# End of the expert loop: row additions moved into the loop, final scatter waits taken from the routing counts, and output stores redistributed over the engines

A Trainium2 kernel in raw Bass, reviewed for correctness before it was run.

## The reference

~~~python
import numpy as np
import jax
import jax.numpy as jnp
def _softmax(x, axis=-1):
    return jax.nn.softmax(x, axis=axis)
def _gelu(x):
    return jax.nn.gelu(x, approximate=True)
def _silu(x):
    return jax.nn.silu(x)
def _sigmoid(x):
    return jax.nn.sigmoid(x)
def _layernorm(x, axis=-1, eps=1e-05):
    m = jnp.mean(x, axis=axis, keepdims=True)
    v = jnp.var(x, axis=axis, keepdims=True)
    return (x - m) / jnp.sqrt(v + eps)
def _scatter_add(tgt, idx, src, axis=0):
    return tgt.at[idx].add(src)
def _segment_sum(src, seg, n):
    return jax.ops.segment_sum(src, seg, n)
kernel_name = 'mk_prb_d1_jaxref_r8_3d9be5'
def setup_inputs(seed: int=0):
    np.random.seed(seed)
    _w = jnp.asarray
    def _L0_attn_setup():
        import jax, jax.numpy as jnp
        import numpy as np
        HEADS = 16
        key = jax.random.key(seed)
        k1, k2, k3, k4 = jax.random.split(key, 4)
        C, T, E = (8, 512, 128)
        D = E // HEADS
        x = jax.random.normal(k1, (C, T, E), dtype=jnp.float32)
        Wq = jax.random.normal(k2, (D, D), dtype=jnp.float32) * (1.0 / np.sqrt(D))
        Wk = jax.random.normal(k3, (D, D), dtype=jnp.float32) * (1.0 / np.sqrt(D))
        Wv = jax.random.normal(k4, (D, D), dtype=jnp.float32) * (1.0 / np.sqrt(D))
        return {'x': x, 'Wq': Wq, 'Wk': Wk, 'Wv': Wv}
    _L0_attn_in = _L0_attn_setup()
    def _L0_ffn_setup():
        import jax, jax.numpy as jnp
        import numpy as np
        DIM = 128
        INTER = 176
        N_EXPERTS = 16
        TOPK = 2
        N_SHARED = 2
        SHARED_INTER = N_SHARED * INTER
        ROUTE_SCALE = 1.0
        key = jax.random.key(seed)
        ks = jax.random.split(key, 16)
        s = 0.02
        return {'x': jax.random.normal(ks[0], (2, 256, DIM), dtype=jnp.float32), 'gate_w': jax.random.normal(ks[1], (DIM, N_EXPERTS), dtype=jnp.float32) * s, 'gate_b': jnp.zeros((N_EXPERTS,), dtype=jnp.float32), 'w1': jax.random.normal(ks[2], (N_EXPERTS, DIM, INTER), dtype=jnp.float32) * s, 'b1': jnp.zeros((N_EXPERTS, INTER), dtype=jnp.float32), 'w3': jax.random.normal(ks[3], (N_EXPERTS, DIM, INTER), dtype=jnp.float32) * s, 'b3': jnp.zeros((N_EXPERTS, INTER), dtype=jnp.float32), 'w2': jax.random.normal(ks[4], (N_EXPERTS, INTER, DIM), dtype=jnp.float32) * s, 'b2': jnp.zeros((N_EXPERTS, DIM), dtype=jnp.float32), 'sw1': jax.random.normal(ks[5], (DIM, SHARED_INTER), dtype=jnp.float32) * s, 'sb1': jax.random.normal(ks[6], (SHARED_INTER,), dtype=jnp.float32) * s, 'sw3': jax.random.normal(ks[7], (DIM, SHARED_INTER), dtype=jnp.float32) * s, 'sb3': jax.random.normal(ks[8], (SHARED_INTER,), dtype=jnp.float32) * s, 'sw2': jax.random.normal(ks[9], (SHARED_INTER, DIM), dtype=jnp.float32) * s, 'sb2': jax.random.normal(ks[10], (DIM,), dtype=jnp.float32) * s}
    _L0_ffn_in = _L0_ffn_setup()
    _d = {'L0_attn_x': _L0_attn_in['x'], 'L0_attn_Wq': _L0_attn_in['Wq'], 'L0_attn_Wk': _L0_attn_in['Wk'], 'L0_attn_Wv': _L0_attn_in['Wv'], 'L0_ffn_gate_w': _L0_ffn_in['gate_w'], 'L0_ffn_gate_b': _L0_ffn_in['gate_b'], 'L0_ffn_w1': _L0_ffn_in['w1'], 'L0_ffn_b1': _L0_ffn_in['b1'], 'L0_ffn_w3': _L0_ffn_in['w3'], 'L0_ffn_b3': _L0_ffn_in['b3'], 'L0_ffn_w2': _L0_ffn_in['w2'], 'L0_ffn_b2': _L0_ffn_in['b2'], 'L0_ffn_sw1': _L0_ffn_in['sw1'], 'L0_ffn_sb1': _L0_ffn_in['sb1'], 'L0_ffn_sw3': _L0_ffn_in['sw3'], 'L0_ffn_sb3': _L0_ffn_in['sb3'], 'L0_ffn_sw2': _L0_ffn_in['sw2'], 'L0_ffn_sb2': _L0_ffn_in['sb2']}
    _x0 = _d['L0_attn_x']
    _d['L0_attn_x'] = jax.random.normal(jax.random.fold_in(jax.random.key(seed), 1), (16, 256, 128), dtype=_x0.dtype)
    del _x0
    return _d
def reference(L0_attn_x, L0_attn_Wq, L0_attn_Wk, L0_attn_Wv, L0_ffn_gate_w, L0_ffn_gate_b, L0_ffn_w1, L0_ffn_b1, L0_ffn_w3, L0_ffn_b3, L0_ffn_w2, L0_ffn_b2, L0_ffn_sw1, L0_ffn_sb1, L0_ffn_sw3, L0_ffn_sb3, L0_ffn_sw2, L0_ffn_sb2):
    def _L0_attn_ref(x, Wq, Wk, Wv):
        import jax, jax.numpy as jnp
        import numpy as np
        HEADS = 16
        C, T, E = x.shape
        H = HEADS
        D = E // H
        xr = x.reshape(C, T, H, D)
        q = jnp.einsum('cthd,ed->cthe', xr, Wq)
        k = jnp.einsum('cthd,ed->cthe', xr, Wk)
        v = jnp.einsum('cthd,ed->cthe', xr, Wv)
        diag_scores = jnp.einsum('cthd,cthd->cth', q, k) / jnp.sqrt(jnp.asarray(E, x.dtype))
        probs = jax.nn.softmax(diag_scores, axis=0)
        vsum = v.sum(axis=1)
        attn = probs[..., None] * vsum[:, None, :, :]
        return attn.reshape(C, T, E)
    def _L0_ffn_ref(x, gate_w, gate_b, w1, b1, w3, b3, w2, b2, sw1, sb1, sw3, sb3, sw2, sb2):
        import jax, jax.numpy as jnp
        import numpy as np
        DIM = 128
        INTER = 176
        N_EXPERTS = 16
        TOPK = 2
        N_SHARED = 2
        SHARED_INTER = N_SHARED * INTER
        ROUTE_SCALE = 1.0
        shape = x.shape
        xf = x.reshape(-1, DIM)
        logits = xf @ gate_w + gate_b
        scores = jax.nn.softmax(logits.astype(jnp.float32), axis=-1)
        top_vals, top_idx = jax.lax.top_k(scores, TOPK)
        weights = (top_vals * ROUTE_SCALE).astype(x.dtype)
        cw = (jax.nn.one_hot(top_idx, N_EXPERTS, dtype=x.dtype) * weights[..., None]).sum(axis=1)
        h = jnp.einsum('td,edh->teh', xf, w1) + b1
        g = jnp.einsum('td,edh->teh', xf, w3) + b3
        a = jax.nn.silu(h) * g
        y = jnp.einsum('teh,ehd,te->td', a, w2, cw) + cw @ b2
        z = jax.nn.silu(xf @ sw1 + sb1) * (xf @ sw3 + sb3) @ sw2 + sb2
        return (y + z).reshape(shape)
    x = L0_attn_x
    xn = _layernorm(x, axis=-1)
    x = x + _L0_attn_ref(xn, L0_attn_Wq, L0_attn_Wk, L0_attn_Wv) + _L0_ffn_ref(xn, L0_ffn_gate_w, L0_ffn_gate_b, L0_ffn_w1, L0_ffn_b1, L0_ffn_w3, L0_ffn_b3, L0_ffn_w2, L0_ffn_b2, L0_ffn_sw1, L0_ffn_sb1, L0_ffn_sw3, L0_ffn_sb3, L0_ffn_sw2, L0_ffn_sb2)
    return x
_drawn_inputs = setup_inputs
def setup_inputs(seed=0):
    import zlib
    import numpy as np
    out = dict(_drawn_inputs(seed))
    spreads = {'L0_ffn_gate_b': (0.0, 0.8),
     'L0_ffn_b1': (0.0, 0.8),
     'L0_ffn_b3': (0.0, 0.8),
     'L0_ffn_b2': (0.0, 0.8)}
    factors = {'L0_ffn_gate_w': 7.468,
     'L0_ffn_w1': 8.0,
     'L0_ffn_w3': 8.0,
     'L0_ffn_w2': 8.0,
     'L0_ffn_sw1': 8.0,
     'L0_ffn_sb1': 8.0,
     'L0_ffn_sw3': 8.0,
     'L0_ffn_sb3': 8.0,
     'L0_ffn_sw2': 8.0,
     'L0_ffn_sb2': 18.143}
    for name, (base, spread) in spreads.items():
        noise = np.random.default_rng([zlib.crc32(name.encode()), seed]).standard_normal(out[name].shape)
        drawn = base * np.exp(spread * noise) if base else spread * noise
        out[name] = jnp.asarray(drawn.astype(out[name].dtype))
    for name, factor in factors.items():
        out[name] = (out[name] * factor).astype(out[name].dtype)
    return out
~~~

## The kernel before

This version passed the check below.

Parts that the change does not touch are left out, as marked.

~~~python
import concourse.bass as bass
from concourse import mybir
from contextlib import ExitStack
ALU = mybir.AluOpType
ACT = mybir.ActivationFunctionType
AX = mybir.AxisListType
F32 = mybir.dt.float32
F32R = mybir.dt.float32r
BF16 = mybir.dt.bfloat16
I32 = mybir.dt.int32
U32 = mybir.dt.uint32
P = 128
C, T = 16, 256
N = C * T
NT = N // P
GT = 4
NG = NT // GT
GW = GT * P
QT = 2 * GT
POOLED = (4, 5)
HT = NT // 2
H, D = 16, 8
NE, F = 16, 176
FH = F // 2
FP = 96
SP3 = 112
F2 = 2 * F
SF = 352
SCH = [(0, 128), (128, 128), (256, 96)]
NB = len(SCH)
NS = (2 * N + NE * (P - 1)) // P
UN = 12
HELD = 4
ROW = P + 16
TOK, CWT = P + 1, P + 2
RS = N // P + 1
ND = NS - 2 * N // P
NSL = NE * RS + ND
NZ = NE + ND
CL, NC = 2, NT // 2
YX = 8
DONE = (HT, HT + 8, HT + 12, HT + 14, NT)
LV = len(DONE) + 1
TAIL = tuple((c, 2) for c in range(0, C - 2, 2)) + ((C - 2, 1), (C - 1, 1))
TAIL_PE = (0, 1)
TAIL_DVE = (2, 3, 4, 5, 6, 7, 8)
TAIL_OUT = (2, 3, 0, 1, 6)
TAIL_SP = (4, 5, 7, 8)
COVER = tuple((2 * t * P + NE * (P - 1)) // P for t in DONE)
FETCH = {59: 0, 61: 1, 63: 2, 65: 3, 74: 4, 76: 5}
LOOPED = 60
NW = 11
KEPT = 4
RAW = 8
WP = P - 1
EARLY = ((2, 3), (5, 6))
EG = 7
G_BANK = (4, 7)
PACE_UP = {0: 4, 1: 5, 4: 6, 14: 8, 18: 9, 20: 10, 23: 11, 25: 12, 27: 13, 42: 16, 43: 17, 48: 18, 49: 19, 54: 20, 56: 21, 58: 22, 59: 23, 62: 24}
PACE_Y = {12: 1, 17: 2, 22: 3, 28: 4, 29: 5, 34: 6, 35: 7, 37: 8}
PACE_W = {21: 1, 24: 2, 26: 3, 31: 4, 40: 5, 44: 6, 50: 7, 53: 8, 57: 9, 60: 10}
PACE_Z = {10: 1, 16: 2, 39: 4, 46: 5, 52: 6}
EPS = 1e-5
BIG = 3.0e38
WQ = NE * F2 // NW
NBIAS = NE * F2
K_ID, K_BLK, K_U, K_ONE = 0, 128, 256, 384
K_REV = 512
K_SLOT = K_REV + NE
K_EOFF = K_SLOT + 1
K_TOK = K_EOFF + NE
K_TOK2 = K_TOK + NT
K_PAD = K_TOK2 + NT
K_FOLD = K_PAD + NZ
K_RND = K_FOLD + P
K_STEP = K_RND + LV * NE
K_GW = K_STEP + LV * NE
K_GB = K_GW + NE
K_SB = K_GB + NE
K_HL = K_SB + 2 * NB
KW = K_HL + NE
WARM = 9
NY = 2 * N + NZ * P
class Chain:
    def __init__(self, eng, sem):
        self.eng, self.sem, self.base, self.n = eng, sem, 0, 0
    def did(self, ins):
        ins.then_inc(self.sem, 1)
        self.n += 1
    def sync(self, ins=None):
        if ins is not None:
            self.did(ins)
        self.eng.wait_ge(self.sem, self.base + self.n)
    def turn(self, start, it, per):
        self.base, self.n = start + it * per, 0
    def after(self, total):
        self.base, self.n = 0, total
def build(nc, d):
    ctx = ExitStack()
    with ctx:
        def sb(name, shape, dt=F32):
            return ctx.enter_context(nc.sbuf_tensor(name, shape, dt))
        def sem(name):
            return ctx.enter_context(nc.semaphore(name))
        xslot = nc.dram_tensor("xslot", (NSL * P, ROW), F32).ap()
        ydram = nc.dram_tensor("ydram", (NY, P), F32).ap()
        vdram = nc.dram_tensor("vdram", (1, C * P), F32).ap()
        bdram = nc.dram_tensor("bdram", (2, NBIAS), F32).ap()
# ... lines 109 to 111 left out
        X = sb("X", [P, NT, P])
        XR = sb("XR", [P, NT, ROW])
# ... lines 114 to 148 left out
        keep = gate[:, 7, 0:NE * HT].rearrange("p (e t) -> p e t", t=HT)
        Vb = gate[:, 0:4].rearrange("p k w -> p (k w)").rearrange("p (c e) -> p c e", c=C)
        sm = sb("sm", [P, 8, NT])
        se = gate[:, 6, 0:3 * LV * NE].rearrange("p (k w) -> p k w", k=3)
        mxa = sb("mxa", [P, 2 * H])
        ntl = sb("ntl", [P, LV * NE], I32)
        idx = sb("idx", [P, 2, NT], I32)
        ge = gate[0:NS, 5, 0:3 * LV * NE].rearrange("p (k w) -> p k w", k=3)
        sz = sb("sz", [P, LV * NE])
        slf = sb("slf", [NS, 2])
        emi = sb("emi", [2, NS], I32)
        padr = sb("padr", [1, NE], I32)
        sS = sb("sS", [P, 2, NB, GW])
        sG = w13l[:].bitcast(F32)[:, 0:2 * NB * GW].rearrange("p (b c w) -> p b c w", b=2, c=NB)
        vS = sb("vS", [C, P])
        def landing(c, w):
            flat, n = (XR[:].rearrange("p t r -> p (t r)"), c) if c < YX else (xnT, c - YX)
            return flat[:, n * 2 * CL * P:(n + w) * 2 * CL * P].rearrange("p (t k e) -> p t k e", k=2, e=P)
        RX = fw[:, 0:UN * ROW].rearrange("p (u r) -> p u r", r=ROW)
        prod_w = prod[:].rearrange("p b w -> p (b w)")
        sg = prod_w[:, 2 * P:2 * P + 2 * F].rearrange("p (b w) -> p b w", b=2)
        ra = prod_w[:, 2 * P + 2 * F:2 * P + 4 * F].rearrange("p (b w) -> p b w", b=2)
        Wk = fw[:, UN * ROW:UN * ROW + (UN + 4) * P]
        yb = Wk[:, 0:UN * P].rearrange("p (u e) -> p u e", e=P)
        raT = Wk[0:FH + 1, UN * P:(UN + 4) * P].rearrange("p (b w) -> p b w", b=2)
        PS = ctx.enter_context(nc.psum_tensor("PS", [P, 8, 512], F32))
        MX, MX2, R1, R2, SUM, CW1, CW2 = range(7)
        ident = kc[:, K_ID:K_ID + P]
        rev_b = kc[:, K_REV:K_REV + NE].rearrange("p (a e) -> p a e", a=1).to_broadcast([P, HT, NE])
        def over_e(col):
            return col.rearrange("p (t a) -> p t a", a=1).to_broadcast([P, HT, NE])
        l_x = [sem(f"l_x{g}") for g in range(NG)]
        l_kc, l_ws, l_sw, l_s2, l_w13, l_w2, l_b = (sem(n) for n in ("l_kc", "l_ws", "l_sw", "l_s2", "l_w13", "l_w2", "l_b"))
        cd, ca, cp = sem("cd"), sem("ca"), sem("cp")
        k_fz, k_bf, k_wbd, k_mbd, k_bh, k_bl, k_keep, k_warm = (sem(n) for n in ("k_fz", "k_bf", "k_wbd", "k_mbd", "k_bh", "k_bl", "k_keep", "k_warm"))
        d_bst, d_bup, d_fill, d_vs, d_vb = (sem(n) for n in ("d_bst", "d_bup", "d_fill", "d_vs", "d_vb"))
        s_var, s_std, s_rs, s_xn, s_xp, s_tp, s_xt = (sem(n) for n in ("s_var", "s_std", "s_rs", "s_xn", "s_xp", "s_tp", "s_xt"))
        s_gl, s_y, s_pr, s_m2 = (sem(n) for n in ("s_gl", "s_y", "s_pr", "s_m2"))
        s_lg, s_dl, s_ds, s_exg, s_exa, s_v, s_vs = (sem(n) for n in ("s_lg", "s_dl", "s_ds", "s_exg", "s_exa", "s_v", "s_vs"))
        s_cum, s_tot, s_rk, s_em, s_idx, s_cw, s_pad, s_sl, s_slt = (
            sem(n) for n in ("s_cum", "s_tot", "s_rk", "s_em", "s_idx", "s_cw", "s_pad", "s_sl", "s_slt"))
        s_up, s_sg, s_si, s_sm, s_z, s_za = (sem(n) for n in ("s_up", "s_sg", "s_si", "s_sm", "s_z", "s_za"))
        s_at, s_ax = sem("s_at"), sem("s_ax")
        k_s1, k_r1 = (sem(n) for n in ("k_s1", "k_r1"))
        d_sc = [[[sem(f"d_sc{k}{h}{q}") for q in range(2)] for h in range(2)] for k in range(2)]
        d_rx = [sem(f"d_rx{u}") for u in range(UN)]
        d_y = [sem(f"d_y{u}") for u in range(UN)]
        r_tp, r_xh, r_xl, r_up, r_sg, r_a, r_at, r_att, r_dn, r_y = (
            sem(n) for n in ("r_tp", "r_xh", "r_xl", "r_up", "r_sg", "r_a", "r_at", "r_att", "r_dn", "r_y"))
        d_yl = [sem(f"d_yl{i}") for i in range(len(TAIL))]
        d_o = sem("d_o")
        r_f, r_fs = sem("r_f"), sem("r_fs")
        p_gate = sem("p_gate")
        s_w, s_wh, s_wl = sem("s_w"), sem("s_wh"), sem("s_wl")
        s_f1, s_f2 = sem("s_f1"), sem("s_f2")
        x_v = d["x"].rearrange("(c p b) e -> p c (b e)", p=P, b=CL)
        out_v = d["out"].rearrange("(c p b) e -> p c (b e)", p=P, b=CL)
        y_v = ydram[0:2 * N, :].rearrange("(p t k) e -> p t k e", t=NT, k=2)
        xs_v = xslot.rearrange("(s p) r -> s p r", p=P)
        def steps(run, between={}):
            for j in range(-1, NS + 4):
                if j in between:
                    between[j]()
                run(j)
        def has(j):
            return 0 <= j < NS
        block = ctx.enter_context(nc.Block(no_gpsimd_drain=True))
        @block.sync
        def _(sp):
            def load_x(g):
                sp.dma_start(X[:, g * GT:(g + 1) * GT, :].rearrange("p (c b) e -> p c (b e)", b=CL),
                             x_v[:, g * GT // CL:(g + 1) * GT // CL, :]).then_inc(l_x[g], 16)
            for g in range(3):
                load_x(g)
            sp.dma_start(kc[:], d["kc"]).then_inc(l_kc, 16)
            load_x(3)
            sp.dma_start(sw13[:], d["sw13"]).then_inc(l_sw, 16)
# ... lines 226 to 249 left out
            sp.wait_ge(s_cw, 4)
            sp.dma_start(Vb.rearrange("p c e -> p (c e)"), vdram.to_broadcast([P, C * P])).then_inc(d_vb, 16)
            sp.wait_ge(d_bst, 32)
            sp.wait_ge(d_fill, 16 + 16 * NE)
# ... lines 254 to 256 left out
            def scattered(h):
                for k in range(2):
                    for q in range(2):
                        sp.wait_ge(d_sc[k][h][q], 16 * QT)
            held = [sp.alloc_register(f"slot{v}") for v in range(HELD)]
            def load(j, u, used):
                at = slice(j, j + 1) if isinstance(j, int) else bass.ds(j, 1)
                sp.reg_load(held[u % HELD], emi[1:2, at])
                if used is not None:
                    sp.wait_ge(d_y[u], 16 * used)
                sl = sp.snap(held[u % HELD], min_val=0, max_val=NSL - 1)
                sp.dma_start(RX[:, u, :], xs_v[bass.ds(sl, 1)].rearrange("s p r -> p (s r)")).then_inc(d_rx[u], 16)
            sp.wait_ge(s_w, KEPT)
            sp.wait_ge(s_em, 1)
            scattered(0)
            for u in range(UN):
                load(u, u, None)
            scattered(1)
            def fetch(i):
                c, w = TAIL[i]
                sp.dma_start(landing(c, w), y_v[:, c * CL:(c + w) * CL, :, :]).then_inc(d_yl[i], 16)
            with sp.Fori(1, LOOPED // UN) as it:
                for u in range(UN):
                    load(it * UN + u, u, it)
            fetch(FETCH[LOOPED - 1])
            for j in range(LOOPED, NS):
                load(j, j % UN, j // UN)
                if j in FETCH:
                    fetch(FETCH[j])
            for j in range(NS - UN, COVER[2]):
                sp.wait_ge(d_y[j % UN], 16 * (j // UN + 1))
            fetch(6)
            for j in range(COVER[2], COVER[3]):
                sp.wait_ge(d_y[j % UN], 16 * (j // UN + 1))
            fetch(7)
            for j in range(COVER[3], NS):
                sp.wait_ge(d_y[j % UN], 16 * (j // UN + 1))
            fetch(8)
            for i in TAIL_SP:
                c, w = TAIL[i]
                sp.wait_ge(s_f2, TAIL_DVE.index(i) + 1)
                sp.dma_start(out_v[:, c:c + w, :],
                             X[:, c * CL:(c + w) * CL, :].rearrange("p (c b) e -> p c (b e)", b=CL)).then_inc(d_o, 16)
            sp.wait_ge(d_o, 16 * len(TAIL))
        @block.gpsimd
        def _(pool):
            ch = Chain(pool, cp)
            def gate():
                pool.sem_inc(p_gate, 1)
            ch.sync(pool.memset(keep, 1.0))
            pool.memset(keep[:, :, 0:1], 0.0).then_inc(k_keep, 1)
# ... lines 308 to 310 left out
            pool.wait_ge(l_kc, 16)
            pool.tensor_copy(lbf[:], kc[:, K_U:K_U + P])
            pool.tensor_copy(eob[:], kc[0:2, K_HL:K_HL + NE])
            pool.tensor_copy(obf[:], kc[:, K_ONE:K_ONE + P]).then_inc(k_bf, 1)
            pool.wait_ge(k_fz, 1)
            pool.tensor_copy(fz.rearrange("p (s r) -> p s r", r=ROW)[:, :, TOK:TOK + 1].bitcast(I32),
                             kc[:, K_PAD:K_PAD + NZ].bitcast(I32).rearrange("p (s a) -> p s a", a=1)).then_inc(k_fz, 1)
            ch.did(pool.tensor_copy(XR[:, :, TOK:TOK + 1].bitcast(I32),
                                    kc[:, K_TOK:K_TOK + NT].bitcast(I32).rearrange("p (s a) -> p s a", a=1)))
            ch.did(pool.tensor_copy(alt[:, :, 0:1].bitcast(I32),
                                    kc[:, K_TOK2:K_TOK2 + NT].bitcast(I32).rearrange("p (s a) -> p s a", a=1)))
            pool.wait_ge(l_ws, 16)
            pool.tensor_tensor(wbd[:], wbd[:], kc[:, K_BLK:K_BLK + P].rearrange("p (a b) -> p a b", a=1)
                               .to_broadcast([P, 3, P]), ALU.mult).then_inc(k_wbd, 1)
            for g in POOLED:
                pool.wait_ge(s_rs, g // 2 + 1)
# ... lines 327 to 332 left out
            for h in range(2):
                for k in range(2):
                    pool.wait_ge(s_idx, 2 * h + k + 1)
                    pool.wait_ge(s_cw, 2 * h + k + 1)
                    for q in range(2):
# ... lines 338 to 341 left out
                        for t in range(part.start, part.stop):
# ... lines 343 to 352 left out
                            n += 1
            def run(j):
                if has(j - 3):
                    v = (j - 3) % UN
                    pool.wait_ge(r_y, j - 2)
                    gate()
                    pool.indirect_dma_start(ydram, bass.IndirectOffsetOnAxis(ap=RX[:, v, TOK:TOK + 1].bitcast(I32), axis=0),
                                            yb[:, v, :], None).then_inc(d_y[v], 16)
            steps(run)
        @block.vector
        def _(dve):
# ... lines 364 to 386 left out
            def first(h):
# ... lines 388 to 390 left out
                ch.sync(dve.tensor_reduce(sm[:, MX, v], at, AX.X, ALU.max))
                dve.tensor_tensor(lg[:, v], at, over_e(sm[:, MX, v]), ALU.subtract).then_inc(s_dl, 1)
                dve.wait_ge(s_dl, h + 1)
                ch.sync(dve.scalar_tensor_tensor(out=eq[:, v], in0=lg[:, v], scalar=0.0, in1=rev_b,
# ... lines 395 to 411 left out
            def weigh(h):
# ... lines 413 to 417 left out
                dve.tensor_tensor(alt[:, v, 1:2], sm[:, CW2, v].rearrange("p (t a) -> p t a", a=1),
                                  XR[:, v, CWT:CWT + 1], ALU.mult).then_inc(s_cw, 1)
            def rank(h):
                dve.wait_ge(k_keep, 1)
                dve.tensor_tensor_scan(cum[:, h].rearrange("p e t -> p (e t)"), keep.rearrange("p e t -> p (e t)"),
                                       mbf[:, h].rearrange("p e t -> p (e t)"), 0.0, ALU.mult, ALU.add).then_inc(s_cum, 1)
            def index(k, h):
                v = half(h)
                m, r = ((m1, R1), (m2, R2))[k]
# ... lines 427 to 462 left out
            def slot_table():
                level, ends, left = (se[:, k, :] for k in range(3))
                lv, lf, size = (v.rearrange("p (k e) -> p k e", e=NE) for v in (level, left, sz[:]))
                slot_no = kc[0:NS, K_SLOT:K_SLOT + 1]
                dve.wait_ge(s_tot, 1)
                dve.tensor_tensor(padr[:], PS[0:1, 4, (LV - 1) * NE:LV * NE], kc[0:1, K_EOFF:K_EOFF + NE], ALU.add).then_inc(s_pad, 1)
                ch.sync(dve.tensor_tensor(ntl[:], PS[:, 4, 0:LV * NE], kc[:, K_RND:K_RND + LV * NE], ALU.add))
                ch.sync(dve.tensor_scalar(ntl[:], ntl[:], 7, None, ALU.arith_shift_right))
                ch.sync(dve.tensor_copy(level, ntl[:]))
                ch.did(dve.tensor_copy(size[:, 0, :], lv[:, 0, :]))
                ch.did(dve.tensor_tensor(size[:, 1:LV, :], lv[:, 1:LV, :], lv[:, 0:LV - 1, :], ALU.subtract))
                ch.sync(dve.tensor_scalar(left, level, -1.0, float(RS), ALU.mult, ALU.add))
                ch.did(dve.tensor_tensor(lf[:, 1:LV, 0:NE - 1], lf[:, 1:LV, 0:NE - 1], lv[:, 0:LV - 1, 1:NE], ALU.add))
                ch.did(dve.scalar_tensor_tensor(out=lf[:, 0:LV - 1, NE - 1], in0=lv[:, 0:LV - 1, 0], scalar=-float(NE * RS),
                                                in1=lf[:, 0:LV - 1, NE - 1], op0=ALU.add, op1=ALU.add))
                ch.sync(dve.tensor_tensor_scan(ends, kc[:, K_ONE:K_ONE + LV * NE], sz[:], 0.0, ALU.mult, ALU.add))
                ch.sync(dve.tensor_tensor(ge[:, 2, :], slot_no.to_broadcast([NS, LV * NE]), ends[0:NS], ALU.is_ge))
                ch.did(dve.tensor_tensor(ge[:, 0, :], ge[:, 2, :], kc[0:NS, K_STEP:K_STEP + LV * NE], ALU.mult))
                ch.sync(dve.tensor_tensor(ge[:, 1, :], ge[:, 2, :], left[0:NS], ALU.mult))
                ch.sync(dve.tensor_reduce(slf[:], ge[:, 0:2, :], AX.X, ALU.add))
                ch.sync(dve.tensor_scalar(slf[:, 0:1], slf[:, 0:1], float(NE - 1), None, ALU.min))
                dve.tensor_tensor(slf[:, 1:2], slf[:, 1:2], slot_no, ALU.add).then_inc(s_sl, 1)
            def slots():
                dve.wait_ge(s_slt, 1)
                dve.tensor_copy(emi[:], PS[0:2, 4, LV * NE:LV * NE + NS]).then_inc(s_em, 1)
            def gated(g, b):
                for c, (_, m) in enumerate(SCH):
                    dve.wait_ge(s_si, g * NB + c + 1)
                    dve.tensor_tensor(sS[0:m, b, c, :], sS[0:m, b, c, :], sG[0:m, b, c, :], ALU.mult).then_inc(s_sm, 1)
            def gated_up(g, c):
                m, k, b = SCH[c][1], (c + g) % 2, g % 2
                dve.wait_ge(s_sg, g * NB + c + 2 * NB + 1)
                dve.scalar_tensor_tensor(out=sS[0:m, b, c, :], in0=PS[0:m, 2 + k, :], scalar=sbc[0:m, c, 1:2],
                                         in1=sS[0:m, b, c, :], op0=ALU.add, op1=ALU.mult).then_inc(s_sm, 1)
            def add_z(g):
                dve.wait_ge(s_z, g + 1)
                v = X[:, g * GT:(g + 1) * GT, :].rearrange("p t e -> p (t e)")
                dve.tensor_tensor(v, PS[:, 5 if g < 2 else 4, :], v, ALU.add).then_inc(s_za, 1)
            def attend(g, z_in):
                for k in range(2):
                    c = g * 2 + k
                    prv = PS[:, 6, c * 2 * H:(c + 1) * 2 * H].rearrange("p (b h) -> p b h", b=2).rearrange(
                        "p b (h a) -> p b h a", a=1).to_broadcast([P, 2, H, D])
                    vbv = Vb[:, c:c + 1, :].rearrange("p a (h e) -> p a h e", h=H).to_broadcast([P, 2, H, D])
                    ins = dve.tensor_tensor(PS[:, 7, k * 2 * P:(k + 1) * 2 * P].rearrange("p (b h e) -> p b h e", b=2, h=H),
                                            prv, vbv, ALU.mult)
                ins.then_inc(s_at, 1)
                dve.wait_ge(s_at, g + 1)
                if z_in:
                    dve.wait_ge(s_za, g + 1)
                v = X[:, g * GT:(g + 1) * GT, :].rearrange("p t e -> p (t e)")
                dve.tensor_tensor(v, PS[:, 7, :], v, ALU.add).then_inc(s_ax, 1)
                dve.wait_ge(s_ax, g + 1)
            def score(g):
# ... lines 517 to 519 left out
                dve.tensor_tensor(prod[:, g % 2, :].rearrange("p (t e) -> p t e", t=GT),
                                  PS[:, 6 + g % 2, :].rearrange("p (t e) -> p t e", t=GT),
                                  XR[:, g * GT:(g + 1) * GT, 0:P], ALU.mult).then_inc(s_pr, 1)
            def tally(g):
                dve.wait_ge(s_pr, g + 1)
# ... lines 525 to 552 left out
            rank(1)
            add_z(1)
            score(0)
            index(0, 1)
            index(1, 1)
            tally(0)
            gated_up(2, 2)
            split(0)
            gated_up(3, 0)
            score(1)
            tally(1)
            gated_up(3, 1)
            split(1)
            score(2)
            slot_table()
            gated_up(3, 2)
            split(2)
            score(3)
            slots()
            tally(2)
            score(4)
            tally(3)
            tally(4)
            split(3)
            add_z(2)
            gated_up(4, 0)
            gated_up(4, 1)
            score(5)
            score(6)
            tally(5)
            gated_up(4, 2)
            tally(6)
# ... lines 585 to 587 left out
            split(4)
            add_z(3)
            shares()
            gated_up(5, 0)
            gated_up(5, 1)
            split(5)
            add_z(4)
            attend(0, True)
            gated_up(5, 2)
            attend(1, True)
# ... lines 598 to 611 left out
            dve.wait_ge(s_w, RAW)
            dve.memset(Wk[64:96, UN * P:(UN + 4) * P], 1.0).then_inc(k_r1, 1)
            gated_up(7, 2)
            attend(6, False)
            split(10)
            def run(j):
                if has(j + 1):
                    b = (j + 1) % 2
                    dve.wait_ge(r_xh, j + 2)
                    dve.tensor_tensor(rxl[:, b, :], PS[:, b, 0:P], rxh[:, b, :].bitcast(F32), ALU.subtract).then_inc(r_xl, 1)
                if has(j):
                    b = j % 2
                    dve.wait_ge(r_sg, j + 1)
                    dve.tensor_tensor(ra[:, b, :], sg[:, b, :], PS[:, 2 + b, F:F2], ALU.mult).then_inc(r_a, 1)
                if has(j - 2):
                    b, v = j % 2, (j - 2) % UN
                    dve.wait_ge(r_dn, j - 1)
                    dve.tensor_scalar(yb[:, v, :], PS[:, 6 + b, 0:P], RX[:, v, CWT:CWT + 1], None, ALU.mult).then_inc(r_y, 1)
            def dense_six():
                attend(7, False)
                add_z(6)
            steps(run, {0: dense_six, 1: lambda: add_z(7)})
            for n, i in enumerate(TAIL_DVE):
                c, w = TAIL[i]
                o = X[:, c * CL:(c + w) * CL, :]
                dve.wait_ge(d_yl[i], 16)
                dve.tensor_tensor(o, landing(c, w)[:, :, 0, :], o, ALU.add).then_inc(s_f1, 1)
                dve.wait_ge(s_f1, n + 1)
                dve.tensor_tensor(o, o, landing(c, w)[:, :, 1, :], ALU.add).then_inc(s_f2, 1)
        @block.scalar
        def _(act):
            def early(n):
                g, c = n // NB, n % NB
                m = SCH[c][1]
# ... lines 646 to 648 left out
            def silus(g):
                for c, (_, m) in enumerate(SCH):
                    act.wait_ge(s_sg, 2 * (g * NB + c) + 2)
                    act.activation(sS[0:m, g, c, :], sS[0:m, g, c, :], ACT.Silu).then_inc(s_si, 1)
# ... lines 653 to 660 left out
            def copies(g):
                act.wait_ge(s_tp, g + 1)
                for k in range(2):
                    act.activation(xnT[:, g * GW + k * T:g * GW + (k + 1) * T], PS[:, g % 2, k * T:(k + 1) * T],
                                   ACT.Copy, accum_out=xsum[:, 2 * g + k:2 * g + k + 1]).then_inc(s_xt, 1)
            def second_exp(h):
                act.wait_ge(s_m2, h + 1)
# ... lines 668 to 673 left out
            def high(q):
                act.wait_ge(s_w, q + 1)
                act.activation(w13h[0:WP, q * WQ:(q + 1) * WQ], PS[0:WP, 5, 0:WQ], ACT.Copy).then_inc(s_wh, 1)
            act.wait_ge(k_warm, 1)
            act.activation(eps[:, 1:2], eps[:, 0:1], ACT.Sqrt)
# ... lines 679 to 696 left out
            act.wait_ge(l_b, 16)
            act.activation(bhi[:], braw[:], ACT.Copy).then_inc(k_bh, 1)
            silus(0)
            copies(6)
            copies(7)
            early(5)
            act.wait_ge(k_mbd, 1)
            act.activation(mbd[:], PS[:, 0, 0:P], ACT.Copy).then_inc(k_mbd, 1)
            act.wait_ge(s_v, 1)
            act.activation(vS[:], PS[0:C, 1, 0:P], ACT.Copy).then_inc(s_vs, 1)
            silus(1)
            shifted_exp(1)
# ... lines 709 to 746 left out
            high(10)
            def run(j):
                if has(j + 1):
                    b = (j + 1) % 2
                    act.wait_ge(r_tp, j + 2)
                    act.activation(rxh[:, b, :], PS[:, b, 0:P], ACT.Copy).then_inc(r_xh, 1)
                if has(j):
                    b = j % 2
                    act.wait_ge(r_up, j + 1)
                    act.activation(sg[:, b, :], PS[:, 2 + b, 0:F], ACT.Silu).then_inc(r_sg, 1)
                if has(j - 1):
                    b = (j - 1) % 2
                    act.wait_ge(r_at, j)
                    act.activation(raT[0:FH, b, :], PS[0:FH, 5 - b, 0:2 * P], ACT.Copy).then_inc(r_att, 1)
            act.wait_ge(k_r1, 1)
            steps(run)
            for i in TAIL_OUT:
                c, w = TAIL[i]
                if i in TAIL_PE:
                    n = TAIL_PE.index(i)
                    act.wait_ge(r_f, n + 1)
                    act.activation(X[:, c * CL:(c + w) * CL, :].rearrange("p t e -> p (t e)"), PS[:, n, :], ACT.Copy).then_inc(r_fs, 1)
                    act.wait_ge(r_fs, n + 1)
                else:
                    act.wait_ge(s_f2, TAIL_DVE.index(i) + 1)
                act.dma_start(out_v[:, c:c + w, :],
                              X[:, c * CL:(c + w) * CL, :].rearrange("p (c b) e -> p c (b e)", b=CL)).then_inc(d_o, 16)
        @block.tensor
        def _(pe):
            def turn(g):
                if g in POOLED:
                    pe.wait_ge(s_xp, POOLED.index(g) + 1)
                else:
                    pe.wait_ge(s_xn, g + 1 - sum(o < g for o in POOLED))
                if g >= 2:
                    pe.wait_ge(s_xt, 2 * g - 2)
                for t in range(GT):
                    ins = pe.transpose(PS[:, g % 2, t * P:(t + 1) * P], XR[:, g * GT + t, 0:P], ident)
                ins.then_inc(s_tp, 1)
            def bias(h):
                pe.matmul(PS[:, G_BANK[h], 0:HT * NE].rearrange("p (t e) -> p t e", e=NE), kc[0:1, K_ONE:K_ONE + P],
                          gb.rearrange("p (a e) -> p a e", a=1).to_broadcast([1, HT, NE]), start=True, stop=False)
            def logits(g):
                pe.wait_ge(s_xt, 2 * g + 2)
                for t in range(g * GT, (g + 1) * GT):
                    k = t % HT
                    ins = pe.matmul(PS[:, G_BANK[t // HT], k * NE:(k + 1) * NE], xnT[:, t * P:(t + 1) * P], gw, start=False, stop=(k == HT - 1))
                ins.then_inc(s_gl, 1)
            def rank(h):
                at = PS[:, 4, h * HT * NE:(h + 1) * HT * NE].rearrange("p (e t) -> p e t", e=NE)
                pe.wait_ge(k_bf, 1)
                pe.wait_ge(s_cum, h + 1)
                pe.matmul(at, lbf[:], mbf[:, h], start=True, stop=False)
                pe.matmul(at, obf[0:2, :], eob[:].rearrange("p (e a) -> p e a", a=1).to_broadcast([2, NE, HT]), start=False, stop=False)
                if h:
                    pe.matmul(at, obf[:], cum[:, 0, :, HT - 1:HT].to_broadcast([P, NE, HT]), start=False, stop=False)
                pe.matmul(at, obf[:], cum[:, h], start=False, stop=True).then_inc(s_rk, 1)
            def project(g):
                if g >= 2:
# ... lines 806 to 811 left out
            def up(g, c):
# ... lines 813 to 819 left out
                pe.matmul(PS[0:m, k, :], sw1[:, f:f + m], xv, start=True, stop=True)
                pe.matmul(PS[0:m, 2 + k, :], sw3[:, f:f + m], xv, start=True, stop=True).then_inc(s_up, 1)
            def fold(q):
                if q:
# ... lines 824 to 827 left out
                pe.matmul(PS[:, 5, 0:WQ], kc[:, K_FOLD:K_FOLD + P], w13[:, q * WQ:(q + 1) * WQ],
                          start=True, stop=True).then_inc(s_w, 1)
            def early(n):
                f, m = SCH[n % NB]
# ... lines 832 to 834 left out
                pe.matmul(PS[0:m, EARLY[n % 2][0], :], sw1[:, f:f + m], xv, start=True, stop=True)
                pe.matmul(PS[0:m, EARLY[n % 2][1], :], sw3[:, f:f + m], xv, start=True, stop=True).then_inc(s_up, 1)
            def down(g):
                b = g % 2
# ... lines 839 to 880 left out
            pe.wait_ge(s_xt, 2 * NG)
            pe.matmul(PS[:, 0, 0:P], wbd[:, 0, :], wbd[:, 1, :], start=True, stop=True).then_inc(k_mbd, 1)
            pe.matmul(PS[0:C, 1, 0:P], xsum[:], wbd[:, 2, :], start=True, stop=True).then_inc(s_v, 1)
            pe.wait_ge(s_sg, 4 * NB)
            pe.wait_ge(k_s1, 1)
# ... lines 886 to 913 left out
            pe.wait_ge(s_sl, 1)
            pe.matmul(PS[0:2, 4, LV * NE:LV * NE + NS], slf[:], ident[0:NS, 0:NS], start=True, stop=True).then_inc(s_slt, 1)
            project(4)
            up(4, 1)
# ... lines 918 to 947 left out
            def expert(u):
                return pe.snap(held[u % HELD], min_val=0, max_val=NE - 1)
            def run(j):
                if has(j + 1):
                    b, v = (j + 1) % 2, (j + 1) % UN
                    if j == 0:
                        pe.wait_ge(s_sm, NG * NB)
                    pe.wait_ge(d_rx[v], 16 * ((j + 1) // UN + 1))
                    pe.transpose(PS[:, b, 0:P], RX[:, v, 1:P + 1], ident).then_inc(r_tp, 1)
                if has(j):
                    b = j % 2
# ... lines 959 to 969 left out
                if has(j - 1):
                    b = (j - 1) % 2
                    pe.wait_ge(r_a, j)
                    if j == 2:
                        pe.wait_ge(s_za, NG)
                    pe.transpose(PS[0:FH, 5 - b, 0:P], ra[:, b, 0:FH], ident)
                    pe.transpose(PS[0:FH, 5 - b, P:2 * P], ra[:, b, FH:F], ident).then_inc(r_at, 1)
                if has(j - 2):
                    b = j % 2
                    e = expert(j - 2)
                    if j == 2:
                        pe.wait_ge(s_ax, NG)
                    pe.wait_ge(r_att, j - 1)
                    if not has(j - 1):
                        pe.wait_ge(r_y, j - 3)
                    for k in range(2):
                        n = FH + 1 - k
                        ins = pe.matmul(PS[:, 6 + b, 0:P], raT[0:n, b, k * P:(k + 1) * P],
                                        w2[0:n, bass.ds(e * 2 * P + k * P, P)], start=(k == 0), stop=(k == 1))
                    ins.then_inc(r_dn, 1)
            read_expert(0, 0)
            steps(run, {0: lambda: down(6), 1: lambda: down(7)})
            pe.wait_ge(r_xl, NS)
            for n, i in enumerate(TAIL_PE):
                c, w = TAIL[i]
                pe.wait_ge(d_yl[i], 16)
                at = PS[:, n, :].rearrange("p (t e) -> p t e", e=P)
                pe.matmul(at, ident, X[:, c * CL:(c + w) * CL, :], start=True, stop=False)
                pe.matmul(at, ident, landing(c, w)[:, :, 0, :], start=False, stop=False)
                pe.matmul(at, ident, landing(c, w)[:, :, 1, :], start=False, stop=True).then_inc(r_f, 1)
def constants():
    import numpy as np
    k = np.zeros((P, KW), np.float32)
    i, j = np.arange(P)[:, None], np.arange(P)[None, :]
    k[:, K_ID:K_ID + P] = i == j
    k[:, K_BLK:K_BLK + P] = i // D == j // D
    k[:, K_U:K_U + P] = -1.0 * (i >= j)
    k[:, K_ONE:K_ONE + P] = 1
    k[:, K_REV:K_REV + NE] = NE - np.arange(NE)
    k[:, K_SLOT] = np.arange(P)
    k[:, K_EOFF:K_EOFF + NE] = np.arange(NE) * (RS * P)
    kb = k.view(np.int32)
    kb[:, K_TOK:K_TOK + NT] = (i * NT + np.arange(NT)[None, :]) * 2
    kb[:, K_TOK2:K_TOK2 + NT] = kb[:, K_TOK:K_TOK + NT] + 1
    kb[:, K_PAD:K_PAD + NZ] = 2 * N + np.arange(NZ)[None, :] * P + i
    k[:, K_RND + NE:K_RND + LV * NE] = P - 1
    k[:, K_STEP:K_STEP + LV * NE] = 1
    k[0, K_HL:K_HL + NE] = np.arange(NE) * (RS // 32 * 32 * P)
    k[1, K_HL:K_HL + NE] = np.arange(NE) * (RS % 32 * P)
    k[:, K_STEP + NE - 1:K_STEP + (LV - 1) * NE:NE] = 1 - NE
    kf = k[:, K_FOLD:K_FOLD + P]
    kf[np.arange(1, P), np.arange(P - 1)] = 1
    kf[0, 0:P - 1] = -1
    return k
def arrays_of(inp):
    import numpy as np
    a = {n: np.asarray(v) for n, v in inp.items()}
    f = "L0_ffn_"
    w13 = np.concatenate([a[f + "w1"], a[f + "w3"]], axis=2)
    b13 = np.concatenate([a[f + "b1"], a[f + "b3"]], axis=1)
    w2 = np.zeros((FP, NE, 2, P), np.float32)
    w2[0:FH] = a[f + "w2"].reshape(NE, 2, FH, P).transpose(2, 0, 1, 3)
    w2[FH, :, 0] = a[f + "b2"]
    kc = constants()
    kc[:, K_GW:K_GW + NE] = a[f + "gate_w"]
    kc[:, K_GB:K_GB + NE] = a[f + "gate_b"]
    for c, (at, m) in enumerate(SCH):
        for k, n in enumerate(("sb1", "sb3")):
            v = a[f + n][at:at + m]
            kc[0:len(v), K_SB + 2 * c + k] = v
    sw2 = np.zeros((256 + SP3, P), np.float32)
    sw2[0:SF] = a[f + "sw2"]
    sw2[SF] = a[f + "sb2"]
    r = {
        "x": a["L0_attn_x"].reshape(N, P),
        "kc": kc,
        "wqk": np.concatenate([np.tile(a["L0_attn_Wq"], (H, H)), np.tile(a["L0_attn_Wk"], (H, H)),
                               np.tile(a["L0_attn_Wv"].T, (H, H))], axis=1),
# ... lines 1048 to 1053 left out
def program(nc, arrays):
    d = {n: nc.dram_tensor(f"in_{n}", v.shape, mybir.dt.from_np(v.dtype), kind="ExternalInput").ap()
         for n, v in arrays.items()}
    d["out"] = nc.dram_tensor("out_0", (N, P), F32, kind="ExternalOutput").ap()
# ... lines 1058 to 1067 left out
~~~

## The change

The change shortens the tail after the expert steps. DVE adds the gathered expert rows of the first five output pieces into `X` in small chunks between loop steps. PE and ACT finish piece 5, and DVE finishes pieces 6 to 8 after the loop. SP no longer waits for the worst-case number of scatters before the last three fetches. DVE turns the cumulative slot counts into per-slot semaphore targets in `fin`, and SP loads these into registers and waits only for the steps that hold needed tokens.

~~~diff
--- before.py
+++ after.py
@@ -41,14 +41,15 @@
 YX = 8
 DONE = (HT, HT + 8, HT + 12, HT + 14, NT)
 LV = len(DONE) + 1
 TAIL = tuple((c, 2) for c in range(0, C - 2, 2)) + ((C - 2, 1), (C - 1, 1))
-TAIL_PE = (0, 1)
-TAIL_DVE = (2, 3, 4, 5, 6, 7, 8)
-TAIL_OUT = (2, 3, 0, 1, 6)
-TAIL_SP = (4, 5, 7, 8)
+LOOP_ADDS = (0, 1, 2, 3, 4)
+TAIL_PE = 5
+TAIL_DVE = (6, 7, 8)
+ADD_AT = (58, 59, 61, 62, 64, 65, 67, 68, 70, 71, 73, 74, 76, 77, 79, 80, 81, 81, 82, 82)
 COVER = tuple((2 * t * P + NE * (P - 1)) // P for t in DONE)
 FETCH = {59: 0, 61: 1, 63: 2, 65: 3, 74: 4, 76: 5}
+FINAL = {6: 3, 7: 4, 8: 5}
 LOOPED = 60
 NW = 11
 KEPT = 4
 RAW = 8
@@ -77,9 +78,11 @@
 K_GW = K_STEP + LV * NE
 K_GB = K_GW + NE
 K_SB = K_GB + NE
 K_HL = K_SB + 2 * NB
-KW = K_HL + NE
+K_FIN = K_HL + NE
+K_FINB = K_FIN + UN
+KW = K_FINB + UN
 WARM = 9
 NY = 2 * N + NZ * P
 class Chain:
     def __init__(self, eng, sem):
@@ -157,8 +160,10 @@
         sz = sb("sz", [P, LV * NE])
         slf = sb("slf", [NS, 2])
         emi = sb("emi", [2, NS], I32)
         padr = sb("padr", [1, NE], I32)
+        fin = sb("fin", [1, len(FINAL) * UN], I32)
+        finf = sb("finf", [1, len(FINAL) * UN])
         sS = sb("sS", [P, 2, NB, GW])
         sG = w13l[:].bitcast(F32)[:, 0:2 * NB * GW].rearrange("p (b c w) -> p b c w", b=2, c=NB)
         vS = sb("vS", [C, P])
         def landing(c, w):
@@ -197,8 +202,9 @@
             sem(n) for n in ("r_tp", "r_xh", "r_xl", "r_up", "r_sg", "r_a", "r_at", "r_att", "r_dn", "r_y"))
         d_yl = [sem(f"d_yl{i}") for i in range(len(TAIL))]
         d_o = sem("d_o")
         r_f, r_fs = sem("r_f"), sem("r_fs")
+        s_fin, s_l1, s_l2 = sem("s_fin"), sem("s_l1"), sem("s_l2")
         p_gate = sem("p_gate")
         s_w, s_wh, s_wl = sem("s_w"), sem("s_wh"), sem("s_wl")
         s_f1, s_f2 = sem("s_f1"), sem("s_f2")
         x_v = d["x"].rearrange("(c p b) e -> p c (b e)", p=P, b=CL)
@@ -270,8 +276,16 @@
             sp.wait_ge(s_em, 1)
             scattered(0)
             for u in range(UN):
                 load(u, u, None)
+            sp.wait_ge(s_fin, 1)
+            last = {}
+            for n, i in enumerate(FINAL):
+                last[i] = {}
+                for j in range(NS - UN, COVER[FINAL[i] - 1]):
+                    last[i][j] = sp.alloc_register(f"last{i}_{j}")
+                    k = n * UN + j - (NS - UN)
+                    sp.reg_load(last[i][j], fin[0:1, k:k + 1])
             scattered(1)
             def fetch(i):
                 c, w = TAIL[i]
                 sp.dma_start(landing(c, w), y_v[:, c * CL:(c + w) * CL, :, :]).then_inc(d_yl[i], 16)
@@ -282,18 +296,25 @@
             for j in range(LOOPED, NS):
                 load(j, j % UN, j // UN)
                 if j in FETCH:
                     fetch(FETCH[j])
-            for j in range(NS - UN, COVER[2]):
-                sp.wait_ge(d_y[j % UN], 16 * (j // UN + 1))
+            def landed(i):
+                for j in range(NS - UN, COVER[FINAL[i] - 1]):
+                    sp.wait_ge(d_y[j % UN], sp.snap(last[i][j], min_val=16 * (j // UN), max_val=16 * (j // UN + 1)))
+            def store_added(i):
+                c, w = TAIL[i]
+                sp.wait_ge(s_l2, 2 * LOOP_ADDS.index(i) + 2)
+                sp.dma_start(out_v[:, c:c + w, :],
+                             X[:, c * CL:(c + w) * CL, :].rearrange("p (c b) e -> p c (b e)", b=CL)).then_inc(d_o, 16)
+            landed(6)
             fetch(6)
-            for j in range(COVER[2], COVER[3]):
-                sp.wait_ge(d_y[j % UN], 16 * (j // UN + 1))
+            landed(7)
             fetch(7)
-            for j in range(COVER[3], NS):
-                sp.wait_ge(d_y[j % UN], 16 * (j // UN + 1))
+            landed(8)
             fetch(8)
-            for i in TAIL_SP:
+            for i in LOOP_ADDS:
+                store_added(i)
+            for i in (7, 8):
                 c, w = TAIL[i]
                 sp.wait_ge(s_f2, TAIL_DVE.index(i) + 1)
                 sp.dma_start(out_v[:, c:c + w, :],
                              X[:, c * CL:(c + w) * CL, :].rearrange("p (c b) e -> p c (b e)", b=CL)).then_inc(d_o, 16)
@@ -481,8 +502,16 @@
                 ch.sync(dve.tensor_tensor(ge[:, 1, :], ge[:, 2, :], left[0:NS], ALU.mult))
                 ch.sync(dve.tensor_reduce(slf[:], ge[:, 0:2, :], AX.X, ALU.add))
                 ch.sync(dve.tensor_scalar(slf[:, 0:1], slf[:, 0:1], float(NE - 1), None, ALU.min))
                 dve.tensor_tensor(slf[:, 1:2], slf[:, 1:2], slot_no, ALU.add).then_inc(s_sl, 1)
+            def final_waits():
+                reach = se[0:1, 1, :].rearrange("p (k e) -> p k e", e=NE)[:, LV - len(FINAL):LV, NE - 1:NE].to_broadcast([1, len(FINAL), UN])
+                at = kc[0:1, K_FIN:K_FIN + UN].rearrange("p (a j) -> p a j", a=1).to_broadcast([1, len(FINAL), UN])
+                base = kc[0:1, K_FINB:K_FINB + UN].rearrange("p (a j) -> p a j", a=1).to_broadcast([1, len(FINAL), UN])
+                ch.sync(dve.tensor_tensor(finf[:].rearrange("p (k j) -> p k j", j=UN), reach, at, ALU.is_gt))
+                dve.scalar_tensor_tensor(out=fin[:].rearrange("p (k j) -> p k j", j=UN),
+                                         in0=finf[:].rearrange("p (k j) -> p k j", j=UN), scalar=16.0, in1=base,
+                                         op0=ALU.mult, op1=ALU.add).then_inc(s_fin, 1)
             def slots():
                 dve.wait_ge(s_slt, 1)
                 dve.tensor_copy(emi[:], PS[0:2, 4, LV * NE:LV * NE + NS]).then_inc(s_em, 1)
             def gated(g, b):
@@ -568,8 +597,9 @@
             gated_up(3, 2)
             split(2)
             score(3)
             slots()
+            final_waits()
             tally(2)
             score(4)
             tally(3)
             tally(4)
@@ -629,9 +659,27 @@
                     dve.tensor_scalar(yb[:, v, :], PS[:, 6 + b, 0:P], RX[:, v, CWT:CWT + 1], None, ALU.mult).then_inc(r_y, 1)
             def dense_six():
                 attend(7, False)
                 add_z(6)
-            steps(run, {0: dense_six, 1: lambda: add_z(7)})
+            def add_rows(n):
+                i, b, k = LOOP_ADDS[n // 4], n // 2 % 2, n % 2
+                c, w = TAIL[i]
+                o = X[:, (c + b) * CL:(c + b + 1) * CL, :]
+                rows = landing(c, w)[:, b * CL:(b + 1) * CL, k, :]
+                if k:
+                    dve.wait_ge(s_l1, n // 2 + 1)
+                else:
+                    dve.wait_ge(d_yl[i], 16)
+                dve.tensor_tensor(o, rows, o, ALU.add).then_inc(s_l2 if k else s_l1, 1)
+            for j in range(-1, NS + 4):
+                if j == 0:
+                    dense_six()
+                if j == 1:
+                    add_z(7)
+                run(j)
+                for n, at in enumerate(ADD_AT):
+                    if at == j:
+                        add_rows(n)
             for n, i in enumerate(TAIL_DVE):
                 c, w = TAIL[i]
                 o = X[:, c * CL:(c + w) * CL, :]
                 dve.wait_ge(d_yl[i], 16)
@@ -759,19 +807,18 @@
                     act.wait_ge(r_at, j)
                     act.activation(raT[0:FH, b, :], PS[0:FH, 5 - b, 0:2 * P], ACT.Copy).then_inc(r_att, 1)
             act.wait_ge(k_r1, 1)
             steps(run)
-            for i in TAIL_OUT:
-                c, w = TAIL[i]
-                if i in TAIL_PE:
-                    n = TAIL_PE.index(i)
-                    act.wait_ge(r_f, n + 1)
-                    act.activation(X[:, c * CL:(c + w) * CL, :].rearrange("p t e -> p (t e)"), PS[:, n, :], ACT.Copy).then_inc(r_fs, 1)
-                    act.wait_ge(r_fs, n + 1)
-                else:
-                    act.wait_ge(s_f2, TAIL_DVE.index(i) + 1)
-                act.dma_start(out_v[:, c:c + w, :],
-                              X[:, c * CL:(c + w) * CL, :].rearrange("p (c b) e -> p c (b e)", b=CL)).then_inc(d_o, 16)
+            c, w = TAIL[TAIL_PE]
+            act.wait_ge(r_f, 1)
+            act.activation(X[:, c * CL:(c + w) * CL, :].rearrange("p t e -> p (t e)"), PS[:, 0, :], ACT.Copy).then_inc(r_fs, 1)
+            act.wait_ge(r_fs, 1)
+            act.dma_start(out_v[:, c:c + w, :],
+                          X[:, c * CL:(c + w) * CL, :].rearrange("p (c b) e -> p c (b e)", b=CL)).then_inc(d_o, 16)
+            c, w = TAIL[TAIL_DVE[0]]
+            act.wait_ge(s_f2, 1)
+            act.dma_start(out_v[:, c:c + w, :],
+                          X[:, c * CL:(c + w) * CL, :].rearrange("p (c b) e -> p c (b e)", b=CL)).then_inc(d_o, 16)
         @block.tensor
         def _(pe):
             def turn(g):
                 if g in POOLED:
@@ -989,15 +1036,14 @@
                     ins.then_inc(r_dn, 1)
             read_expert(0, 0)
             steps(run, {0: lambda: down(6), 1: lambda: down(7)})
             pe.wait_ge(r_xl, NS)
-            for n, i in enumerate(TAIL_PE):
-                c, w = TAIL[i]
-                pe.wait_ge(d_yl[i], 16)
-                at = PS[:, n, :].rearrange("p (t e) -> p t e", e=P)
-                pe.matmul(at, ident, X[:, c * CL:(c + w) * CL, :], start=True, stop=False)
-                pe.matmul(at, ident, landing(c, w)[:, :, 0, :], start=False, stop=False)
-                pe.matmul(at, ident, landing(c, w)[:, :, 1, :], start=False, stop=True).then_inc(r_f, 1)
+            c, w = TAIL[TAIL_PE]
+            pe.wait_ge(d_yl[TAIL_PE], 16)
+            at = PS[:, 0, :].rearrange("p (t e) -> p t e", e=P)
+            pe.matmul(at, ident, X[:, c * CL:(c + w) * CL, :], start=True, stop=False)
+            pe.matmul(at, ident, landing(c, w)[:, :, 0, :], start=False, stop=False)
+            pe.matmul(at, ident, landing(c, w)[:, :, 1, :], start=False, stop=True).then_inc(r_f, 1)
 def constants():
     import numpy as np
     k = np.zeros((P, KW), np.float32)
     i, j = np.arange(P)[:, None], np.arange(P)[None, :]
@@ -1016,8 +1062,10 @@
     k[:, K_STEP:K_STEP + LV * NE] = 1
     k[0, K_HL:K_HL + NE] = np.arange(NE) * (RS // 32 * 32 * P)
     k[1, K_HL:K_HL + NE] = np.arange(NE) * (RS % 32 * P)
     k[:, K_STEP + NE - 1:K_STEP + (LV - 1) * NE:NE] = 1 - NE
+    k[0, K_FIN:K_FIN + UN] = np.arange(NS - UN, NS)
+    k[0, K_FINB:K_FINB + UN] = np.arange(NS - UN, NS) // UN * 16
     kf = k[:, K_FOLD:K_FOLD + P]
     kf[np.arange(1, P), np.arange(P - 1)] = 1
     kf[0, 0:P - 1] = -1
     return k
~~~

## The check

The check is the build for the chip, then a run in the instruction-level simulator with its race detector on. The run must end, and the outputs must be finite and agree with the reference within bounds. The ways it can end:

A. it passes
B. a data race: two accesses to the same memory (SBUF, PSUM or DRAM) that nothing orders, a PSUM bank conflict among them
C. a semaphore race: a wait that different increments can meet, or an increment or clear that is not ordered with a wait and can change what the wait sees
D. deadlock or hang: instructions wait on each other for ever, whether the build finds the cycle, the simulator stops, or the run times out
E. NaN or inf turns up in an output or on the way
F. wrong values: finite, but they differ from the reference by more than the check allows
G. a read of memory that was never written or still holds another tile's data, or an access out of bounds
H. the build refuses the kernel: no space, an operand or instruction that the hardware rules do not allow, or a check of the builder such as low-precision accumulation
I. the chip stops the program with an error

## The review, before the run

**Constants.** NS = 79, UN = 12 and NS-UN = 67. LV = 6 and COVER = (47, 63, 71, 75, 79). TAIL has nine pieces, and pieces 6, 7 and 8 are tiles 24-27, 28-29 and 30-31.

**Dynamic waits (most new logic).**
- `ends` is a scan of `sz` in level-major order, so its element (k, 15) is the number of slots through level k.
- `reach` takes levels 3..5, which match DONE 28, 30 and 32 and so pieces 6, 7 and 8.
- Step j is needed exactly when `reach > j`. This gives 16*(j//12), plus 16 if needed: 80/96 for j = 67..71 and 96/112 for j = 72..78. These agree with the `snap` bounds.
- Steps below 67 are covered, because load j waits for step j-12 and load 78 comes before `landed(6)`.
- The low target was already met by that load, so it cannot block.
- `ends` never exceeds COVER, so the j ranges are long enough.
- Empty slots sit at NE*RS and above. Their TOK rows are at or beyond 2N, so an unawaited scatter does not touch rows that `fetch` reads. Fetches 0-5 already ran beside live scatters before the change.

**`fin` and `finf`.**
- `finf` is ordered by `ch.sync`. `fin` is ordered by `s_fin`, which SP waits on before `reg_load`.
- All 36 entries are written, and the largest index used is 2*12+11 = 35.
- The values are small exact integers.
- Both inputs of each operation start at partition 0.
- The new `kc` columns are filled in `constants()`, and KW grows with them.
- `ends` lives in `gate[:, 6]` and is now read later. The shown code between is `gated_up`, `split`, `score` and `slots`, and what is visible writes elsewhere. `Vb` covers only `gate[:, 0:4]`.

**Additions in the loop.**
- ADD_AT has 20 entries for 5 pieces x 2 blocks x 2 ranks. Its maximum is 82, the last j of `range(-1, NS + 4)`, so all of them run.
- The second add waits for `s_l1 >= n // 2 + 1`, which its own first add supplies. The Trainium skill's VectorE page says program order alone does not make such a read-after-write safe, and the wait is present.
- SP waits for `s_l2` = 2, 4, 6, 8, 10, and ten increments occur.
- Each chunk is [128, 2, 128] on both sides.

**Deadlock.**
- `fetch(0)` follows load 59 and needs scatter 47, whose result DVE made at j = 49. DVE waits on it at j = 58.
- `fetch(1)` needs step 49 against j = 64. `fetch(2)` needs 51 against 70, and `fetch(3)` needs 53 against 76.
- `fetch(4)` follows load 74, needs step 62, and is awaited at j = 81. No cycle exists.
- SP's wait on `s_fin` comes after `s_em` and depends only on DVE work already reachable.

**X and landing buffers.**
- Pieces 0-4 (tiles 0-19) belong to DVE, piece 5 (20-23) to PE and ACT, and 6-8 (24-31) to DVE. They are disjoint.
- Earlier `attend` and `add_z` writes are ordered through PE's `s_za` and `s_ax` waits, on the path that leads to `d_yl`.
- Landing slices and the FETCH steps are unchanged.

**PSUM bank 0.** `pe.wait_ge(r_xl, NS)` still precedes the piece-5 matmuls. The output is 512 fp32, one bank. ACT waits for `r_f` = 1.

**Completion.** `d_o` receives five stores for LOOP_ADDS, two for pieces 7 and 8, and two from ACT: nine, which equals `16 * len(TAIL)`. `s_f2` targets 1, 2 and 3 match TAIL_DVE.

**Numerics.** Only the engine that does the fp32 sums changes, and only for pieces 0, 1 and 5.

**Least trusted.**
- `last` holds 24 registers live across SP's loop, beside four `held` ones; the shown code does not give the budget. A register-valued wait itself exists already, in `16 * used` with `it`.
- Scatters of empty slots are no longer awaited by anyone. With about 72 slots used, steps 72-78 have no final wait. No later access conflicts with them, and each `d_y` increment still follows the previous one through the load that reused the slot.
- SBUF grows by about 400 bytes per partition, and three semaphores are added.

Chances: A 74%, B 5%, C 5%, D 3%, E 1%, F 2%, G 1%, H 8%, I 1%.

Forecast: A

## The result

The version failed with a semaphore race.

~~~text
SemaphoreRace: The program ends on core 0 but no engine of the core is ordered after these semaphore increments. Wait for each on core 0 before the program ends (a plain Pool drain also waits for Pool's own DMAs):
  semaphore $188 d_y0: Pool (I-1448) (incremented it to 112)
  semaphore $189 d_y1: Pool (I-1453) (incremented it to 112)
  semaphore $190 d_y2: Pool (I-1458) (incremented it to 112)
  semaphore $191 d_y3: Pool (I-1463) (incremented it to 112)
  semaphore $192 d_y4: Pool (I-1468) (incremented it to 112)
  semaphore $193 d_y5: Pool (I-1473) (incremented it to 112)
  semaphore $194 d_y6: Pool (I-1478) (incremented it to 112)
~~~

## The repair

A later version passed the same check. Against the failing version:

~~~diff
--- before.py
+++ after.py
@@ -276,54 +276,55 @@
             sp.wait_ge(s_em, 1)
             scattered(0)
             for u in range(UN):
                 load(u, u, None)
             sp.wait_ge(s_fin, 1)
             last = {}
             for n, i in enumerate(FINAL):
                 last[i] = {}
                 for j in range(NS - UN, COVER[FINAL[i] - 1]):
-                    last[i][j] = sp.alloc_register(f"last{i}_{j}")
                     k = n * UN + j - (NS - UN)
-                    sp.reg_load(last[i][j], fin[0:1, k:k + 1])
+                    last[i][j] = sp.value_load(fin[0:1, k:k + 1], min_val=16 * (j // UN), max_val=16 * (j // UN + 1))
             scattered(1)
             def fetch(i):
                 c, w = TAIL[i]
                 sp.dma_start(landing(c, w), y_v[:, c * CL:(c + w) * CL, :, :]).then_inc(d_yl[i], 16)
             with sp.Fori(1, LOOPED // UN) as it:
                 for u in range(UN):
                     load(it * UN + u, u, it)
             fetch(FETCH[LOOPED - 1])
             for j in range(LOOPED, NS):
                 load(j, j % UN, j // UN)
                 if j in FETCH:
                     fetch(FETCH[j])
             def landed(i):
                 for j in range(NS - UN, COVER[FINAL[i] - 1]):
-                    sp.wait_ge(d_y[j % UN], sp.snap(last[i][j], min_val=16 * (j // UN), max_val=16 * (j // UN + 1)))
+                    sp.wait_ge(d_y[j % UN], last[i][j])
             def store_added(i):
                 c, w = TAIL[i]
                 sp.wait_ge(s_l2, 2 * LOOP_ADDS.index(i) + 2)
                 sp.dma_start(out_v[:, c:c + w, :],
                              X[:, c * CL:(c + w) * CL, :].rearrange("p (c b) e -> p c (b e)", b=CL)).then_inc(d_o, 16)
             landed(6)
             fetch(6)
             landed(7)
             fetch(7)
             landed(8)
             fetch(8)
             for i in LOOP_ADDS:
                 store_added(i)
             for i in (7, 8):
                 c, w = TAIL[i]
                 sp.wait_ge(s_f2, TAIL_DVE.index(i) + 1)
                 sp.dma_start(out_v[:, c:c + w, :],
                              X[:, c * CL:(c + w) * CL, :].rearrange("p (c b) e -> p c (b e)", b=CL)).then_inc(d_o, 16)
+            for j in range(NS - UN, NS):
+                sp.wait_ge(d_y[j % UN], 16 * (j // UN + 1))
             sp.wait_ge(d_o, 16 * len(TAIL))
         @block.gpsimd
         def _(pool):
             ch = Chain(pool, cp)
             def gate():
                 pool.sem_inc(p_gate, 1)
             ch.sync(pool.memset(keep, 1.0))
             pool.memset(keep[:, :, 0:1], 0.0).then_inc(k_keep, 1)
             pool.memset(fz, 0.0).then_inc(k_fz, 1)
~~~

## Which parts matter

Each of these was run through the same check:

- only the part of the repair at lines 285 to 287 (from `last[i][j] = sp.alloc_register(f"last{i}_{j}")`) of the failing version: failed with a semaphore race, as before
- only the part of the repair at lines 302 to 302 (from `sp.wait_ge(d_y[j % UN], sp.snap(last[i][j], min_val=16 * (j // UN), ma`) of the failing version: failed with a semaphore race, as before
- the repair without its part at lines 302 to 302 (from `sp.wait_ge(d_y[j % UN], sp.snap(last[i][j], min_val=16 * (j // UN), ma`) of the failing version: passed the check
- the repair without its part at lines 321 to 321 (from `sp.wait_ge(d_o, 16 * len(TAIL))`) of the failing version: failed with a semaphore race, as before

## Why

**The fault.** Pool's last scatters make semaphore increments that nothing waits for before the program ends. Each scatter ends in `.then_inc(d_y[v], 16)`, with `v = (j - 3) % UN` in Pool's `run`, so step s uses semaphore s % 12. NS is 79.

Steps 72 to 78 are the seventh use of d_y0 to d_y6, and their increments bring those semaphores to 7 × 16 = 112. The message lists exactly these seven semaphores, each "incremented it to 112".

**How the waits were lost.** The version before ended its SP waits with `for j in range(COVER[3], NS):` over `sp.wait_ge(d_y[j % UN], 16 * (j // UN + 1))`. For steps 75 to 78 this waited for 112, and the two loops above it waited for 96 for steps 67 to 71 and for 112 for steps 72 to 74. These waits guarded the fetches, and they were also the only shown waits that covered the final scatters.

The change replaced them with `landed(i)`, whose target is read from `fin`. That target is 16*(j // 12), plus 16 only if `reach > j`. For steps 72 to 78 the choice is 96 or 112.

With the low target, `sp.wait_ge` asks d_y0 to d_y6 for 96. SP had already waited for that value, because `load(j, j % UN, j // UN)` waits for `16 * used`, which is 96 for loads 72 to 78. Such a wait adds no order after the increment to 112.

SP then issues `fetch(8)` and the stores, and ends on `sp.wait_ge(d_o, 16 * len(TAIL))`, which says nothing about `d_y`. The block is opened with `no_gpsimd_drain=True`, and no Pool drain is seen in the shown code. The message names a plain Pool drain as another way to cover Pool's DMAs.

**What the list says about the data.** d_y7 to d_y11 are absent, although they reach their final 96 at steps 67 to 71 and only `landed` waits for that value. If the checker follows the targets of the run, those steps took the high target and steps 72 to 78 the low one, so `reach` for piece 8 was 72. This is inferred from the list; no value of `fin` was printed.

**The repair.** The part at line 321 adds, before the `d_o` wait, a loop over `range(NS - UN, NS)` that waits for `16 * (j // UN + 1)`. Those 12 waits are fixed numbers: 96 on d_y7 to d_y11 and 112 on d_y0 to d_y6. They hold for any routing.

Without this part the repair failed as before, so the repair depends on it. By the code it cures the fault, because SP now cannot finish until every final scatter has completed. Fetches 6 to 8 keep their shorter, data-dependent waits, since the full waits come after all fetches and SP stores are issued.

The other two parts do not remove the fault. `sp.value_load` at lines 285 to 287 alone failed as before, and so did dropping `sp.snap` at line 302 alone. The repair without the line 302 part passed, so that part is not needed.

**Not settled.** The line 321 part alone was not run. The failing version got past the build and its only printed complaint is the missing waits, so that part alone probably suffices. Whether a Pool drain would also pass was not run.

## On a chip

Possibly, but no run on a chip is shown. The skill's page "DMA: Bandwidth & Descriptors" says that the semaphore increment follows the landing of the data and that a DMA semaphore must be 0 at first use, so a scatter still in flight when the program ends could add to a semaphore that the next program uses. The outputs of this execution do not depend on the unawaited scatters, as the code's targets are built to leave out only steps that a fetch does not need.

## The review in hindsight

The review found the event itself and then let it go: "Scatters of empty slots are no longer awaited by anyone. With about 72 slots used, steps 72-78 have no final wait." It closed this with "No later access conflicts with them, and each `d_y` increment still follows the previous one through the load that reused the slot."

That closes a memory conflict and the order between increments. It assumed without checking that an increment may remain unordered when the program ends. Its own finding that the low target "was already met by that load, so it cannot block" also meant that such a wait adds no order.

The section on completion counted only `d_o` and `s_f2`. Asking there which wait covers each semaphore's last increment would have shown d_y0 to d_y6 at 112 with no sure wait. The removed lines with `16 * (j // UN + 1)` had supplied it, and `no_gpsimd_drain=True` was in view. The forecast was A, with 5% on C.

Its arithmetic for the targets, the `s_l1` and `s_l2` counts and the nine stores on `d_o` is consistent with the repair, which leaves them alone.

## What to carry to other kernels

When a change weakens or removes a wait, list everything the old wait ordered, the end of the program included. For each semaphore that a DMA increments, take the value of its last increment and find a wait that reaches that value for every possible input (a plain Pool drain also waits for Pool's own DMAs); on a semaphore that is only incremented, a `wait_ge` for a value that the same engine has already waited for adds no order. If a wait is shortened to start work early, check that the full wait still stands before whatever needs the rest, the end of the program included; this repair put it near the end.
